# A change to a kernel

A Trainium2 kernel in raw Bass. Each change is traced through the code before it is run; then its result is given, and at the end why.

## The inputs

From the reference program:

~~~python
kernel_name = 'mk_adaln_attn_ffn_d1_seqx_r8_4bf9a1'
~~~

The reference program's inputs, by name, type and shape:

~~~text
x: float32 [4, 256, 256]
fside_BxSxS_0: float32 [4, 256, 256]
cond_512: float32 [4, 64]
L0_cond_w: float32 [256]
L0_cond_u: float32 [256]
L0_attn_Wq: float32 [2048, 256]
L0_attn_Wk: float32 [512, 256]
L0_attn_Wv: float32 [512, 256]
L0_attn_Wo: float32 [256, 2048]
L0_attn_q_scale: float32 [128]
L0_attn_k_scale: float32 [128]
L0_cond2_w: float32 [256]
L0_cond2_u: float32 [256]
L0_ffn_gate_w: float32 [64, 256]
L0_ffn_mask_up_w: float32 [8, 256, 8]
L0_ffn_gate_proj_w: float32 [8, 176, 256]
L0_ffn_up_proj_w: float32 [8, 176, 256]
L0_ffn_down_proj_w: float32 [8, 256, 176]
L0_ffn_inv_map: int32 [8, 8]
~~~

## The kernel

This version passes the check below. Parts that the changes do not touch are left out, as marked.

~~~python
from contextlib import ExitStack
import concourse.bass as bass
from concourse import mybir
ALU = mybir.AluOpType
ACT = mybir.ActivationFunctionType
F32 = mybir.dt.float32
F32R = mybir.dt.float32r
I32 = mybir.dt.int32
X = mybir.AxisListType.X
B, T, C = 4, 256, 256
NH, NKV, D = 16, 4, 128
REP = NH // NKV
G, GS, FI = 8, 8, 176
E = G * GS
TOPK = 8
P = 128
CH = C // P
NPAIR, PT_ = 2, 512
TPP = PT_ // P
FT = G * FI // P
EPS = 1e-6
NEG_BIG = -1.0e30
NSTAGE, NSLOT = 3, 5
KCAP = 30.0
ORDER = [("A", 0), ("D0", 3), ("L", 5), ("bg", 0), ("C", 1), ("D1", 3), ("N", 0), ("B", 0), ("X", 1), ("bg", 0),
         ("F", 5), ("S", 1), ("E", 4), ("rest", 0)]
def make_plan():
    plan = []
    def wkv(layer, b):
        return [("wkv", layer, b, k) for k in range(9)]
    def kv_k(p, half):
        t0 = 2 * half
        return [("K1", p, t0), ("K1", p, t0 + 1), ("K2", p, t0), ("K2", p, t0 + 1), ("K3", p, t0), ("K3", p, t0 + 1)]
    def kv_v(p, half):
        return [("V", p, 2 * half), ("V", p, 2 * half + 1)]
# ... lines 36 to 50 left out
        bg[21 + k // 2].append(s)
    for k, s in enumerate(wkv(2, 1)):
        bg[26 + k // 2].append(s)
    for k in range(8):
        bg[min(31 + k, 37)].append(("route", 0, k))
    for p in range(NPAIR):
        for g in range(1, NKV):
# ... lines 58 to 63 left out
    NI = 16 * NPAIR
# ... lines 65 to 77 left out
        for kind, back in ORDER:
# ... lines 79 to 98 left out
                plan.append((kind, m))
        assert not todo
        plan += late_k
    last = wkv(2, 2) + wkv(2, 3) + [("route", 1, k) for k in range(8)]
    NF = FT * NPAIR
    plan += [("split", "F", 0), ("split", "F", 1), ("split", "F", 2)]
    per = {m: [] for m in range(NF)}
# ... lines 106 to 121 left out
PLAN = make_plan()
BLOCKS = [s for s in PLAN if s[0] in ("R", "small", "split")]
BLOCK_NO = {s: n for n, s in enumerate(BLOCKS)}
SPLITS = [s for s in BLOCKS if s[0] in ("split", "small")]
SPLIT_NO = {s: n for n, s in enumerate(SPLITS)}
BLOCK_COLS = {"R": 4 * FI, "small": 256, "K": 1024, "V": 1024, "Q": 1024, "O": 1024, "F": 768}
PROJ_SPLITS = [s for s in SPLITS if s[0] == "split" and s[1] in "KVQ"]
def last_projection(s):
    if s[1] == "Q":
        return PROJ[("A", 4 * s[2] + 3)]
    return PROJ[("K1" if s[1] == "K" else "V", s[2], TPP - 1)]
def slot_of(s):
    if s[1] in "KVQ":
        return PROJ_SPLITS.index(s) % 3
    if s[1] == "O":
        return 3 + s[2] % 2
    return s[2] % NSLOT
def numbered(kinds):
    return {s: n for n, s in enumerate([s for s in PLAN if s[0] in kinds])}
TOK = numbered(("K1", "A"))
PROJ = {s: n for n, s in enumerate([s for s in PLAN if s[0] in ("K1", "A", "V", "R")
                                    or (s[0] == "route" and s[2] not in (2, 5))])}
PROJ_STEPS = list(PROJ)
WKV_CALL = {}
# ... lines 146 to 148 left out
TR_STEPS = [s for s in PLAN if s[0] in ("K3", "B", "D")]
TR = {s: n for n, s in enumerate(TR_STEPS)}
VNO = numbered(("V",))
RNO = numbered(("R",))
KNO = numbered(("K3",))
ROOT = numbered(("K2", "C"))
ND, NA, NPL = 22, 4, 3
def item(m):
    p, r = divmod(m, 16)
    g, t = divmod(r, 4)
    return p, g, t, t // 2, t % 2
def units_before(m):
    return m + m // 2
def unit_heads(ti, j):
    return range(REP) if ti == 0 else range(2 * j, 2 * j + 2)
# ... lines 164 to 167 left out
def program(nc, ins, out):
    ctx = ExitStack()
    with ctx:
        def sb(name, shape, dt=F32):
            return ctx.enter_context(nc.sbuf_tensor(name, shape, dt))
        def pb(name):
            return ctx.enter_context(nc.psum_tensor(name, [P, 512], F32))
        def sem(name):
            return ctx.enter_context(nc.semaphore(name))
        xT = sb("xT", [P, CH, B * T])
        fT = sb("fT", [P, CH, B * T])
        const = sb("const", [P, 128 + 256 + 1])
        ident, mask, iota = const[:, 0:128], const[:, 128:384], const[:, 384:385]
        vecs = sb("vecs", [P, 10])
        cond = sb("cond", [P, B, 64])
        imap = sb("imap", [E, E], I32)
        imapf = sb("imapf", [E, E])
# ... lines 185 to 192 left out
        WH = sb("WH", [P, NSLOT, 1024], F32R)
        WL = sb("WL", [P, NSLOT, 1024], F32R)
        GWH = sb("GWH", [P, CH, 128], F32R)
        GWL = sb("GWL", [P, CH, 128], F32R)
        IND = sb("IND", [64, FT * P], F32R)
        RH = sb("RH", [P, NPAIR, CH, PT_], F32R)
        RL = sb("RL", [P, NPAIR, CH, PT_], F32R)
        EK, EKV, EUK, EUF, NF, NB, DF, DB, SG = (sb(n, [P, CH, T]) for n in
                                                 ("EK", "EKV", "EUK", "EUF", "NF", "NB", "DF", "DB", "SG"))
        kT = sb("kT", [P, NKV, PT_])
        V = sb("V", [P, TPP, NKV * D])
        QS = sb("QS", [P, 2, REP * D])
        QT = sb("QT", [P, 2, REP, P])
        junk = sb("junk", [P, REP, D])
        NST = 8
        SS, VAR, LN, Y0, NA_, NB_, RQ = (sb(n, [P, NST, REP]) for n in ("SS", "VAR", "LN", "Y0", "NA_", "NB_", "RQ"))
        MX, NBI, RS, RI = (sb(n, [P, 4, REP]) for n in ("MX", "NBI", "RS", "RI"))
        PR = sb("PR", [P, 6, 512])
        PTS = sb("PTS", [P, 2, 2, REP, P])
        OH = sb("OH", [P, 1024], F32R)
        OL = sb("OL", [P, 1024], F32R)
        EXH = sb("EXH", [P, 2, FT * P], F32R)
        EXL = sb("EXL", [64, 2, FT * P], F32R)
        SX = sb("SX", [P, B * T], F32R)
        SCX = sb("SCX", [64, B * T], F32R)
        bmask = V[:, :, :].rearrange("p t n -> p (t n)").rearrange("p (c g d e) -> p c g d e", c=CH, g=G, d=2)
        mup = sb("mup", [P, CH, E])
        LT = EK[0:E, :, :].rearrange("p c n -> p (c n)")
        LG, SC, MR, FL = (x[:, h, :].rearrange("p (a n) -> p a n", a=TPP) for x in (EKV, EUK) for h in range(2))
        T8 = sb("T8", [P, TPP, 8])
        r4a, r4b, r4c = (sb(n, [P, TPP]) for n in ("r4a", "r4b", "r4c"))
        g8a, g8b = (sb(n, [P, TPP, G]) for n in ("g8a", "g8b"))
        ST = EUF[:, :, :].rearrange("p c n -> p (c n)").rearrange("p (a d e) -> p a d e", a=TPP, d=2)
        STS = sb("STS", [P, TPP, 64])
        OHs = OH[:, :].rearrange("p (h t) -> p h t", h=REP)
        OLs = OL[:, :].rearrange("p (h t) -> p h t", h=REP)
        acc = [pb("acc0"), pb("acc1")]
        proj = pb("proj")
# ... lines 231 to 237 left out
        proj_full tr_full tok_ready sumsq_done var_ready rs_act rq_ready kn_ready q_turned k_turned v_ready table_hi table_lo
        scores_full max_ready bias_ready exp_done rinv_ready p_ready pt_act pt_dve ov_full o_hi o_lo wo_done x1_ready
        gate_full up_full scal_full tanh_done gate_used up_used a_ready a_hi a_lo y_full result_ready
        rt_act rt_vec dve_link act_link pool_link""".split()
        s = {n: sem(n) for n in names}
        staged = [sem(f"staged{k}") for k in range(NSTAGE)]
        block = ctx.enter_context(nc.Block())
        def cols(b):
            return slice(b * T, (b + 1) * T)
        def wait_split(eng, step):
            eng.wait_ge(s["split_lo"], SPLIT_NO[step] + 1)
        def wait_r(eng, b, layer):
            eng.wait_ge(s["wkv_dve"], ND * (WKV_CALL[(layer, b)] + 1))
        def wait_proj_free(eng, step):
# ... lines 252 to 257 left out
            elif q[0] == "V":
                eng.wait_ge(s["v_ready"], VNO[q] + 1)
            elif q[0] == "R":
                eng.wait_ge(s["table_lo"], RNO[q] + 1)
            elif q[2] in (0, 3):
                eng.wait_ge(s["rt_act"], RT_ACT[q[2]] + 6 * q[1])
            else:
                eng.wait_ge(s["rt_vec"], RT_VEC[q[2]] + 6 * q[1])
        RT_ACT = {0: 1, 2: 2, 3: 3, 5: 4, 6: 5, 7: 6}
        RT_VEC = {1: 1, 2: 2, 4: 3, 5: 4, 6: 5, 7: 6}
        def wait_turned(eng, t):
            q = TR_STEPS[t]
            if q[0] == "K3":
                eng.wait_ge(s["k_turned"], KNO[q] + 1)
            elif q[0] == "B":
                eng.wait_ge(s["q_turned"], q[1] + 1)
            elif q[2] == 0:
                eng.wait_ge(s["pt_act"], q[1] + 1)
            else:
                eng.wait_ge(s["pt_dve"], q[1] // 2 + 1)
# ... lines 278 to 284 left out
        def _(sp):
            sp.dma_start(vecs[:], ins["vecs"]).then_inc(s["vecs_in"], 16)
            sp.dma_start(cond[:], ins["cond"]).then_inc(s["cond_in"], 16)
            sp.dma_start(fT[:, :, cols(0)], ins["fT"][:, :, cols(0)]).then_inc(s["side_in0"], 16)
            sp.dma_start(xT[:, :, cols(0)], ins["xT"][:, :, cols(0)]).then_inc(s["x_in0"], 16)
            sp.dma_start(const[:], ins["const"]).then_inc(s["consts_in"], 16)
            sp.dma_start(mup[:], ins["mup"]).then_inc(s["mup_in"], 16)
            def load(n):
                step = BLOCKS[n]
                if n >= NSTAGE:
                    old = BLOCKS[n - NSTAGE]
                    if old[0] == "R":
                        sp.wait_ge(s["proj_full"], PROJ[old] + 1)
                    else:
                        sp.wait_ge(s["split_lo"], SPLIT_NO[old] + 1)
                w = BLOCK_COLS[step[1] if step[0] == "split" else step[0]]
                if step[0] == "R":
                    src = ins["tables"][step[1]]
                elif step[0] == "small":
                    src = ins["gate"]
                elif step[1] == "F":
                    src = ins["ffn"][step[2] % FT]
                else:
                    src = {"K": ins["wk"], "V": ins["wv"], "Q": ins["wq"][step[2] % NKV],
                           "O": ins["wo"][step[2] % NKV]}[step[1]]
                sp.dma_start(stage[:, n % NSTAGE, 0:w], src).then_inc(staged[n % NSTAGE], 16)
            for n in range(3):
                load(n)
            sp.dma_start(fT[:, :, cols(1)], ins["fT"][:, :, cols(1)]).then_inc(s["side_in1"], 16)
            sp.dma_start(xT[:, :, cols(1)], ins["xT"][:, :, cols(1)]).then_inc(s["x_in1"], 16)
            sp.dma_start(imap[:], ins["imap"]).then_inc(s["imap_in"], 16)
            for n in range(3, 8):
                load(n)
            sp.dma_start(fT[:, :, cols(2)], ins["fT"][:, :, cols(2)]).then_inc(s["side_in2"], 16)
            sp.dma_start(xT[:, :, cols(2)], ins["xT"][:, :, cols(2)]).then_inc(s["x_in2"], 16)
            sp.dma_start(fT[:, :, cols(3)], ins["fT"][:, :, cols(3)]).then_inc(s["side_in3"], 16)
            sp.dma_start(xT[:, :, cols(3)], ins["xT"][:, :, cols(3)]).then_inc(s["x_in3"], 16)
            sp.dma_start(PR[0:64, 0:3, :].rearrange("p a n -> p (a n)")[:, 0:FT * P], ins["ind"]).then_inc(s["ind_in"], 16)
            for n in range(8, len(BLOCKS)):
                load(n)
            for p in range(NPAIR):
                sp.wait_ge(s["result_ready"], 2 * (p + 1))
                tok = slice(p * PT_, (p + 1) * PT_)
                sp.dma_start(out[:, :, tok], xT[:, :, tok]).then_inc(s["stores_done"], 16)
            sp.wait_ge(s["stores_done"], 16 * NPAIR)
        @block.gpsimd
        def _(pool):
            link = [0]
            def linked(i):
                link[0] += 1
                i.then_inc(s["pool_link"], 1)
                pool.wait_ge(s["pool_link"], link[0])
            linked(pool.memset(V[:], 0.0))
            pool.memset(STS[:], 0.0).then_inc(s["zeros_ready"], 1)
            pool.wait_ge(s["mup_in"], 16)
            for g in range(G):
                for dup in range(2):
                    i = pool.tensor_copy(bmask[:, :, g, dup, GS * g:GS * g + GS], mup[:, :, GS * g:GS * g + GS])
                    if g == G - 1 and dup == 1:
                        i.then_inc(s["bmask_ready"], 1)
            for st in PLAN:
                if st[0] == "small" or st[0] == "split":
                    n, blk = SPLIT_NO[st], BLOCK_NO[st]
                    src = stage[:, blk % NSTAGE, :]
                    pool.wait_ge(staged[blk % NSTAGE], 16 * (blk // NSTAGE + 1))
                    pool.wait_ge(s["split_hi"], n + 1)
                    if st[0] == "small":
                        w = CH * P
                        hi, lo = (x[:, :, :].rearrange("p c n -> p (c n)") for x in (GWH, GWL))
                    else:
                        w = BLOCK_COLS[st[1]]
                        hi, lo = WH[:, slot_of(st), 0:w], WL[:, slot_of(st), 0:w]
                    pool.tensor_tensor(lo, src[:, 0:w], hi.bitcast(F32), ALU.subtract).then_inc(s["split_lo"], 1)
                elif st[0] == "wkv":
                    _, L, b, k = st
                    w = WKV_CALL[(L, b)]
                    f = fT[:, :, cols(b)]
                    if k == 2:
                        pool.wait_ge(s["wkv_act"], NA * w + 2)
                        if w:
                            pool.wait_ge(s["wkv_dve"], ND * w)
                        pool.wait_ge(s[f"side_in{b}"], 16)
                        pool.tensor_tensor(EUF[:], EUK[:], f, ALU.mult).then_inc(s["wkv_pool"], 1)
                    if k == 3:
                        pool.wait_ge(s["wkv_pool"], NPL * w + 1)
                        pool.wait_ge(s["wkv_dve"], ND * w + 4)
                        pool.tensor_tensor(EUF[:], EUF[:], EKV[:], ALU.subtract).then_inc(s["wkv_pool"], 1)
                        pool.tensor_tensor(EUK[:], EUK[:], EK[:], ALU.subtract).then_inc(s["wkv_pool"], 1)
                elif st[0] == "S":
                    m = st[1]
                    p, g, t, bb, ti = item(m)
                    for j in range(ti + 1):
                        u = units_before(m) + j
                        hs = unit_heads(ti, j)
                        nh = len(hs)
                        pr = PR[:, u % 6, :].rearrange("p (h n) -> p h n", h=nh)
                        pool.wait_ge(s["rinv_ready"], u + 1)
                        pool.tensor_tensor(pr, pr, RI[:, m % 4, hs[0]:hs[0] + nh].rearrange("p (h o) -> p h o", o=1).broadcast_to([P, nh, 512 // nh]),
                                           ALU.mult).then_inc(s["p_ready"], 1)
                elif st[0] == "G":
                    f = st[1]
                    sl = slice(512 * (f % 2), 512 * (f % 2) + 512)
                    pool.wait_ge(s["a_hi"], f + 1)
                    pool.tensor_tensor(OL[:, sl], PR[:, 4 + f % 2, :], OH[:, sl].bitcast(F32),
                                       ALU.subtract).then_inc(s["a_lo"], 1)
        @block.scalar
        def _(act):
            def exp(o, i, **k):
                return nc.scalar.activation(o, i, ACT.Exp, **k)
# ... lines 394 to 400 left out
            for st in PLAN:
# ... lines 402 to 466 left out
                elif st[0] == "V":
                    act.wait_ge(s["proj_full"], PROJ[st] + 1)
                    if st[1] == 1:
                        act.wait_ge(s["ov_full"], 14 + (2 if st[2] >= 2 else 0))
                    nc.scalar.copy(V[:, st[2], :], proj[:]).then_inc(s["v_ready"], 1)
                elif st[0] == "R":
                    g = st[1]
                    act.wait_ge(s["proj_full"], PROJ[st] + 1)
                    nc.scalar.copy(EXH[:, :, g * FI:(g + 1) * FI], proj[:, 0:2 * FI].rearrange("p (a n) -> p a n", a=2)).then_inc(s["table_hi"], 1)
                elif st[0] == "B":
                    m, t = st[1], TR[st]
                    act.wait_ge(s["tr_full"], t + 1)
# ... lines 479 to 506 left out
                elif st[0] == "E":
# ... lines 508 to 510 left out
                    if m >= 2:
                        act.wait_ge(s["wo_done"], m // 2)
                    nc.scalar.copy(OHs[:, :, P * ti:P * ti + P], ov[:].rearrange("p (h n) -> p h n", h=REP)).then_inc(s["o_hi"], 1)
                elif st[0] == "route":
                    _, p, k = st
                    tok = slice(p * PT_, (p + 1) * PT_)
                    if k in (0, 3, 6, 7):
                        act.wait_ge(s["proj_full"], PROJ[st] + 1)
                    if k in (0, 3):
                        if k == 0 and p:
                            act.wait_ge(s["proj_full"], PROJ[("route", 0, 7)] + 1)
                        nc.scalar.copy(LT, proj[0:E, :]).then_inc(s["rt_act"], 1)
                    if k == 2:
                        act.wait_ge(s["rt_vec"], 6 * p + RT_VEC[1])
                        exp(LG, LG).then_inc(s["rt_act"], 1)
                    if k == 5:
                        act.wait_ge(s["rt_vec"], 6 * p + RT_VEC[4])
                        exp(MR, MR).then_inc(s["rt_act"], 1)
                    if k == 6:
                        nc.scalar.copy(SX[:, tok], proj[:]).then_inc(s["rt_act"], 1)
                    if k == 7:
                        nc.scalar.copy(SCX[:, tok], proj[0:64, :]).then_inc(s["rt_act"], 1)
                elif st[0] == "G":
                    f = st[1]
                    act.wait_ge(s["gate_full"], f + 1)
# ... lines 536 to 543 left out
                    else:
                        act.wait_ge(s["wo_done"], 16)
                    nc.scalar.copy(OH[:, 512 * (f % 2):512 * (f % 2) + 512], PR[:, 4 + f % 2, :]).then_inc(s["a_hi"], 1)
                if st == ("wkv", 1, 1, 8):
                    act.wait_ge(s["ind_in"], 16)
                    nc.scalar.copy(IND[:], PR[0:64, 0:3, :].rearrange("p a n -> p (a n)")[:, 0:FT * P]).then_inc(s["indicator_ready"], 1)
        @block.vector
        def _(dve):
            v = nc.vector
            link = [0]
            def linked(i):
                link[0] += 1
                i.then_inc(s["dve_link"], 1)
                dve.wait_ge(s["dve_link"], link[0])
# ... lines 558 to 570 left out
            def wkv(L, b, k):
                w = WKV_CALL[(L, b)]
                f = fT[:, :, cols(b)]
                n0 = ND * w
                def done(i):
                    i.then_inc(s["wkv_dve"], 1)
                def after(n):
                    dve.wait_ge(s["wkv_dve"], n0 + n)
                if k == 0:
                    dve.wait_ge(s[f"side_in{b}"], 16)
                    if w:
                        dve.wait_ge(s["wkv_dve"], n0)
                        dve.wait_ge(s["wkv_pool"], NPL * w)
                    if (L, b) == (2, 2):
                        dve.wait_ge(s["proj_full"], PROJ[("route", 0, 7)] + 1)
                    done(v.tensor_scalar(EK[:], f, KCAP, None, ALU.min))
                    for ch in range(CH):
                        done(v.tensor_scalar(EUK[:, ch, :], f[:, ch, :], vecs[:, 4 * (L - 1) + 2 + ch:4 * (L - 1) + 3 + ch], KCAP,
                                             ALU.add, ALU.min))
                elif k == 2:
                    dve.wait_ge(s["wkv_act"], NA * w + 1)
                    done(v.tensor_tensor(EKV[:], EK[:], f, ALU.mult))
                elif k in (3, 4):
                    after(4)
                    ch = k - 3
                    d = decay[:, L - 1, ch, b:b + 1].broadcast_to([P, T])
                    done(v.tensor_tensor_scan(NF[:, ch, :], d, EKV[:, ch, :], 0.0, ALU.mult, ALU.add))
                    done(v.tensor_tensor_scan(DF[:, ch, :], d, EK[:, ch, :], 0.0, ALU.mult, ALU.add))
                    done(v.tensor_tensor_scan(NB[:, ch, ::-1], d, EKV[:, ch, ::-1], 0.0, ALU.mult, ALU.add))
                    done(v.tensor_tensor_scan(DB[:, ch, ::-1], d, EK[:, ch, ::-1], 0.0, ALU.mult, ALU.add))
                elif k == 5:
                    after(12)
                    done(v.tensor_tensor(NF[:], NF[:], NB[:], ALU.add))
                    done(v.tensor_tensor(DF[:], DF[:], DB[:], ALU.add))
                    dve.wait_ge(s["wkv_pool"], NPL * w + 3)
                    after(13)
                    done(v.tensor_tensor(NF[:], NF[:], EUF[:], ALU.add))
                    after(14)
                    done(v.tensor_tensor(DF[:], DF[:], EUK[:], ALU.add))
                    after(16)
                    done(v.tensor_scalar(DF[:], DF[:], 1e-8, None, ALU.max))
                    dve.wait_ge(s["wkv_act"], NA * w + 3)
                    after(17)
                    done(v.scalar_tensor_tensor(out=DF[:], in0=SG[:], scalar=1.0, in1=DF[:], op0=ALU.add, op1=ALU.mult))
                elif k == 6:
                    after(18)
                    done(v.reciprocal(DF[:, 0, :], DF[:, 0, :]))
                    done(v.reciprocal(DF[:, 1, :], DF[:, 1, :]))
                    after(20)
                    done(v.scalar_tensor_tensor(out=NF[:], in0=NF[:], scalar=mix[:, b:b + 1], in1=DF[:], op0=ALU.mult, op1=ALU.mult))
                elif k == 8:
                    dve.wait_ge(s["wkv_act"], NA * w + 4)
                    hi = RH[:, b // 2, :, cols(b % 2)]
                    done(v.tensor_tensor(RL[:, b // 2, :, cols(b % 2)], NF[:], hi.bitcast(F32), ALU.subtract))
# ... lines 625 to 637 left out
            def refine(st):
                e = TOK[st]
                dve.wait_ge(s["rs_act"], e + 1)
                y, a, b_, r, var = (x[:, e % NST, :] for x in (Y0, NA_, NB_, RQ, VAR))
                linked(v.scalar_tensor_tensor(out=a, in0=y, scalar=-0.5, in1=var, op0=ALU.mult, op1=ALU.mult))
                linked(v.tensor_tensor(b_, a, y, ALU.mult))
                v.scalar_tensor_tensor(out=r, in0=b_, scalar=1.5, in1=y, op0=ALU.add, op1=ALU.mult).then_inc(s["rq_ready"], 1)
            def route(p, k):
                tok = slice(p * PT_, (p + 1) * PT_)
                def last(i):
                    i.then_inc(s["rt_vec"], 1)
                def spread(x, n):
                    return x.rearrange("p a (b o) -> p a b o", o=1).broadcast_to([P, TPP, G, n])
                def spread3(x):
                    return x.rearrange("p (a o) -> p a o", o=1).broadcast_to([P, TPP, E])
                pj = proj[:, 0:TPP * E].rearrange("p (a n) -> p a n", a=TPP)
                if k == 1:
                    dve.wait_ge(s["proj_full"], PROJ[("route", p, 1)] + 1)
                    linked(v.tensor_reduce(r4a[:], pj, X, ALU.max))
                    last(v.tensor_tensor(LG, pj, spread3(r4a[:]), ALU.subtract))
                elif k == 2:
                    dve.wait_ge(s["rt_act"], 6 * p + 2)
                    linked(v.tensor_reduce(r4b[:], LG, X, ALU.add))
                    linked(v.reciprocal(r4c[:], r4b[:]))
                    linked(v.tensor_tensor(SC, LG, spread3(r4c[:]), ALU.mult))
# ... lines 663 to 671 left out
                elif k == 4:
                    dve.wait_ge(s["proj_full"], PROJ[("route", p, 4)] + 1)
                    linked(v.tensor_copy(FL, pj))
                    linked(v.tensor_reduce(g8a[:], FL.rearrange("p a (g j) -> p a g j", g=G), X, ALU.add))
                    linked(v.tensor_copy(STS[:, :, 0:G], g8a[:]))
                    linked(v.tensor_copy(STS[:, :, 32:32 + G], g8a[:]))
                    linked(v.tensor_scalar(MR, FL, 0.0, -1e9, ALU.is_equal, ALU.mult))
                    linked(v.tensor_tensor(MR, MR, FL, ALU.add))
                    m4 = MR.rearrange("p a (g j) -> p a g j", g=G)
                    linked(v.tensor_reduce(g8b[:], m4, X, ALU.max))
                    last(v.tensor_tensor(m4, m4, spread(g8b[:], GS), ALU.subtract))
                elif k == 5:
                    dve.wait_ge(s["rt_act"], 6 * p + 4)
                    m4 = MR.rearrange("p a (g j) -> p a g j", g=G)
                    linked(v.tensor_reduce(g8a[:], m4, X, ALU.add))
                    linked(v.reciprocal(g8b[:], g8a[:]))
                    linked(v.tensor_tensor(FL.rearrange("p a (g j) -> p a g j", g=G), m4, spread(g8b[:], GS), ALU.mult))
                    linked(v.tensor_copy(ST[:, :, 0, :], FL))
                    last(v.tensor_copy(ST[:, :, 1, :], FL))
                elif k == 6:
                    dve.wait_ge(s["rt_act"], 6 * p + 5)
                    last(v.tensor_tensor(SX[64:128, tok], proj[64:128, :], SX[64:128, tok].bitcast(F32), ALU.subtract))
                elif k == 7:
                    dve.wait_ge(s["rt_act"], 6 * p + 6)
                    last(v.tensor_tensor(SCX[32:64, tok], proj[32:64, :], SCX[32:64, tok].bitcast(F32), ALU.subtract))
            for st in PLAN:
                if st[0] == "wkv":
# ... lines 699 to 701 left out
                elif st[0] == "K2":
# ... lines 703 to 707 left out
                    v.tensor_tensor(qs, qs, RQ[:, e % NST, :].rearrange("p (h o) -> p h o", o=1).broadcast_to([P, REP, D]),
                                    ALU.mult).then_inc(s["kn_ready"], 1)
                elif st[0] == "R":
                    g = st[1]
                    dve.wait_ge(s["table_hi"], RNO[st] + 1)
                    v.tensor_tensor(EXL[:, :, g * FI:(g + 1) * FI], proj[0:64, 0:2 * FI].rearrange("p (a n) -> p a n", a=2),
                                    EXH[0:64, :, g * FI:(g + 1) * FI].bitcast(F32), ALU.subtract).then_inc(s["table_lo"], 1)
                elif st[0] == "C":
                    m = st[1]
                    p, g, t, bb, ti = item(m)
# ... lines 718 to 794 left out
        def _(pe):
            mm, tp = nc.tensor.matmul, nc.tensor.transpose
            def three(o, lh, ll, rh, rl, first, last):
                mm(o, lh, rh, start=first, stop=False, skip_group_check=True)
                mm(o, lh, rl, start=False, stop=False, skip_group_check=True)
                return mm(o, ll, rh, start=False, stop=last, skip_group_check=True)
            def wblock(st, lo, hi):
                return WH[:, slot_of(st), lo:hi], WL[:, slot_of(st), lo:hi]
            def project(st, p, t, wst):
                wait_split(pe, wst)
                wait_r(pe, 2 * p + t // 2, 1)
                wait_proj_free(pe, st)
                for ch in range(CH):
                    a = [x[:, p, ch, P * t:P * t + P] for x in (RH, RL)]
                    w = wblock(wst, 512 * ch, 512 * ch + 512)
                    i = three(proj[:], a[0], a[1], w[0], w[1], ch == 0, ch == CH - 1)
                i.then_inc(s["proj_full"], 1)
            def turn(st, blocks):
                t = TR[st]
                if t >= 2:
                    wait_turned(pe, t - 2)
                for k, x in enumerate(blocks):
                    i = tp(tr[t % 2][:, P * k:P * k + P], x, ident)
                i.then_inc(s["tr_full"], 1)
            pe.wait_ge(s["consts_in"], 16)
            for st in PLAN:
# ... lines 821 to 898 left out
                elif st[0] == "route":
# ... lines 900 to 906 left out
                        for ch in range(CH):
                            i = three(proj[:], GWH[:, ch, :], GWL[:, ch, :], RH[:, p, ch, :], RL[:, p, ch, :], ch == 0, ch == CH - 1)
                    elif k == 1:
                        pe.wait_ge(s["rt_act"], 6 * p + 1)
                        for t in range(TPP):
                            i = tp(proj[:, E * t:E * t + E], LT[:, P * t:P * t + P], ident[0:E, 0:E])
                    elif k == 3:
                        pe.wait_ge(s["rt_vec"], 6 * p + RT_VEC[2])
                        for t in range(TPP):
                            i = tp(proj[0:E, P * t:P * t + P], SC[:, t, :], ident)
                    elif k == 4:
                        pe.wait_ge(s["rt_act"], 6 * p + 3)
                        pe.wait_ge(s["onehot_ready"], 1)
                        for t in range(TPP):
                            i = mm(proj[:, E * t:E * t + E], LT[:, P * t:P * t + P], onehot[:], start=True, stop=True)
                    elif k == 6:
                        pe.wait_ge(s["rt_vec"], 6 * p + RT_VEC[5])
                        for t in range(TPP):
                            i = tp(proj[:, P * t:P * t + P], ST[:, t, :, :].rearrange("p d e -> p (d e)"), ident)
                    elif k == 7:
                        pe.wait_ge(s["zeros_ready"], 1)
                        for t in range(TPP):
                            i = tp(proj[0:64, P * t:P * t + P], STS[:, t, :], ident)
                    i.then_inc(s["proj_full"], 1)
                elif st[0] == "G":
                    f = st[1]
# ... lines 933 to 935 left out
                    wait_r(pe, 2 * p + 1, 2)
                    tok = slice(p * PT_, (p + 1) * PT_)
                    mcols = slice(P * m, P * m + P)
                    for a, bank in ((0, sc[f % 2]), (1, tr[f % 2])):
                        if a == 0:
                            if f >= 2:
                                pe.wait_ge(s["gate_used"], f - 1)
# ... lines 943 to 950 left out
                            w = wblock(wst, 256 * a + P * ch, 256 * a + P * ch + P)
                            three(bank[:], w[0], w[1], RH[:, p, ch, :], RL[:, p, ch, :], ch == 0, False)
                        if a == 0:
                            pe.wait_ge(s["rt_vec"], 6 * p + 5)
                            if f == 0:
                                pe.wait_ge(s["table_lo"], G)
                        mm(bank[:], EXH[:, a, mcols], SX[:, tok], start=False, stop=False, skip_group_check=True)
                        i = mm(bank[:], EXL[:, a, mcols], SX[0:64, tok], start=False, stop=True, skip_group_check=True)
                        i.then_inc(s["gate_full" if a == 0 else "up_full"], 1)
                    if f:
                        pe.wait_ge(s["a_ready"], f)
                    else:
                        pe.wait_ge(s["o_lo"], 32)
                        pe.wait_ge(s["indicator_ready"], 1)
                    pe.wait_ge(s["rt_vec"], 6 * p + 6)
                    mm(ov[:], IND[:, mcols], SCX[:, tok], start=True, stop=True).then_inc(s["scal_full"], 1)
                elif st[0] == "Y":
                    f = st[1]
# ... lines 969 to 980 left out
def kernel(**inputs):
# ... lines 982 to 984 left out
    def chunked(w):
        return np.ascontiguousarray(w.T.reshape(CH, P, -1).transpose(1, 0, 2))
# ... lines 987 to 993 left out
    cv += [i["L0_attn_q_scale"].reshape(P, 1), i["L0_attn_k_scale"].reshape(P, 1)]
    a["vecs"] = np.ascontiguousarray(np.concatenate(cv, axis=1))
    tri = np.where(np.arange(P)[None, :] <= np.arange(P)[:, None], 0.0, NEG_BIG).astype(f32)
    a["const"] = np.concatenate([np.eye(P, dtype=f32), np.zeros((P, P), f32), tri, np.arange(P, dtype=f32)[:, None]], axis=1)
    ind = np.zeros((64, FT * P), f32)
    for g in range(G):
        ind[g, g * FI:(g + 1) * FI] = 1.0
        ind[32 + g, g * FI:(g + 1) * FI] = 1.0
# ... lines 1002 to 1018 left out
    arrays, ins = {}, {}
    for name, x in a.items():
        arrays[f"in_{name}"] = x
        ins[name] = nc.dram_tensor(f"in_{name}", x.shape, mybir.dt.from_np(x.dtype), kind="ExternalInput").ap()
    out = nc.dram_tensor("out_0", (P, CH, B * T), F32, kind="ExternalOutput").ap()
# ... lines 1024 to 1028 left out
~~~

## The check

Each version is built for the chip and then run in the instruction-level simulator with its race detector on. The run must end, and the outputs must be finite and agree with the reference within bounds. A version can fail by a data race, a semaphore race, a deadlock, NaN or inf, wrong values, a read of memory that it has not written, or a refusal by the build. The simulator fills memory that was never written with NaN and refuses most reads of bytes that still belong to an earlier tile.

## Change 1, to the kernel above

~~~diff
--- before.py
+++ after.py
@@ -22,6 +22,10 @@
 NEG_BIG = -1.0e30
 NSTAGE, NSLOT = 3, 5
 KCAP = 30.0
+SECOND = 5 * P
+HALF_COLS = 6 * P
+def table_col(g):
+    return g * FI - SECOND * (g // 4)
 ORDER = [("A", 0), ("D0", 3), ("L", 5), ("bg", 0), ("C", 1), ("D1", 3), ("N", 0), ("B", 0), ("X", 1), ("bg", 0),
          ("F", 5), ("S", 1), ("E", 4), ("rest", 0)]
 def make_plan():
@@ -51,7 +55,7 @@
         bg[21 + k // 2].append(s)
     for k, s in enumerate(wkv(2, 1)):
         bg[26 + k // 2].append(s)
-    for k in range(8):
+    for k in range(9):
         bg[min(31 + k, 37)].append(("route", 0, k))
     for p in range(NPAIR):
         for g in range(1, NKV):
@@ -99,7 +103,7 @@
                 plan.append((kind, m))
         assert not todo
         plan += late_k
-    last = wkv(2, 2) + wkv(2, 3) + [("route", 1, k) for k in range(8)]
+    last = wkv(2, 2) + wkv(2, 3) + [("route", 1, k) for k in range(9)]
     NF = FT * NPAIR
     plan += [("split", "F", 0), ("split", "F", 1), ("split", "F", 2)]
     per = {m: [] for m in range(NF)}
@@ -176,8 +180,9 @@
             return ctx.enter_context(nc.semaphore(name))
         xT = sb("xT", [P, CH, B * T])
         fT = sb("fT", [P, CH, B * T])
-        const = sb("const", [P, 128 + 256 + 1])
+        const = sb("const", [P, 128 + 256 + 3])
         ident, mask, iota = const[:, 0:128], const[:, 128:384], const[:, 384:385]
+        table_rest, soft_rest = const[:, 385:386], const[:, 386:387]
         vecs = sb("vecs", [P, 10])
         cond = sb("cond", [P, B, 64])
         imap = sb("imap", [E, E], I32)
@@ -194,7 +199,7 @@
         WL = sb("WL", [P, NSLOT, 1024], F32R)
         GWH = sb("GWH", [P, CH, 128], F32R)
         GWL = sb("GWL", [P, CH, 128], F32R)
-        IND = sb("IND", [64, FT * P], F32R)
+        IND = sb("IND", [P, FT * P], F32R)
         RH = sb("RH", [P, NPAIR, CH, PT_], F32R)
         RL = sb("RL", [P, NPAIR, CH, PT_], F32R)
         EK, EKV, EUK, EUF, NF, NB, DF, DB, SG = (sb(n, [P, CH, T]) for n in
@@ -211,19 +216,18 @@
         PTS = sb("PTS", [P, 2, 2, REP, P])
         OH = sb("OH", [P, 1024], F32R)
         OL = sb("OL", [P, 1024], F32R)
-        EXH = sb("EXH", [P, 2, FT * P], F32R)
-        EXL = sb("EXL", [64, 2, FT * P], F32R)
-        SX = sb("SX", [P, B * T], F32R)
-        SCX = sb("SCX", [64, B * T], F32R)
-        bmask = V[:, :, :].rearrange("p t n -> p (t n)").rearrange("p (c g d e) -> p c g d e", c=CH, g=G, d=2)
+        EX = sb("EX", [P, 2, 2, HALF_COLS], F32R)
+        SX = sb("SX", [P, 2, B * T], F32R)
+        SCX = sb("SCX", [P, B * T], F32R)
+        bmask = V[:, :, :].rearrange("p t n -> p (t n)").rearrange("p (c g d e) -> p c g d e", c=CH, g=G, d=16)
         mup = sb("mup", [P, CH, E])
         LT = EK[0:E, :, :].rearrange("p c n -> p (c n)")
         LG, SC, MR, FL = (x[:, h, :].rearrange("p (a n) -> p a n", a=TPP) for x in (EKV, EUK) for h in range(2))
         T8 = sb("T8", [P, TPP, 8])
         r4a, r4b, r4c = (sb(n, [P, TPP]) for n in ("r4a", "r4b", "r4c"))
         g8a, g8b = (sb(n, [P, TPP, G]) for n in ("g8a", "g8b"))
-        ST = EUF[:, :, :].rearrange("p c n -> p (c n)").rearrange("p (a d e) -> p a d e", a=TPP, d=2)
-        STS = sb("STS", [P, TPP, 64])
+        ST = sb("ST", [P, TPP, 2, 4, 4, GS])
+        STS = sb("STS", [P, TPP, P])
         OHs = OH[:, :].rearrange("p (h t) -> p h t", h=REP)
         OLs = OL[:, :].rearrange("p (h t) -> p h t", h=REP)
         acc = [pb("acc0"), pb("acc1")]
@@ -238,7 +242,7 @@
         proj_full tr_full tok_ready sumsq_done var_ready rs_act rq_ready kn_ready q_turned k_turned v_ready table_hi table_lo
         scores_full max_ready bias_ready exp_done rinv_ready p_ready pt_act pt_dve ov_full o_hi o_lo wo_done x1_ready
         gate_full up_full scal_full tanh_done gate_used up_used a_ready a_hi a_lo y_full result_ready
-        rt_act rt_vec dve_link act_link pool_link""".split()
+        soft_copied rt_act rt_vec dve_link act_link pool_link""".split()
         s = {n: sem(n) for n in names}
         staged = [sem(f"staged{k}") for k in range(NSTAGE)]
         block = ctx.enter_context(nc.Block())
@@ -260,11 +264,11 @@
             elif q[0] == "R":
                 eng.wait_ge(s["table_lo"], RNO[q] + 1)
             elif q[2] in (0, 3):
-                eng.wait_ge(s["rt_act"], RT_ACT[q[2]] + 6 * q[1])
+                eng.wait_ge(s["rt_act"], RT_ACT[q[2]] + 7 * q[1])
             else:
-                eng.wait_ge(s["rt_vec"], RT_VEC[q[2]] + 6 * q[1])
-        RT_ACT = {0: 1, 2: 2, 3: 3, 5: 4, 6: 5, 7: 6}
-        RT_VEC = {1: 1, 2: 2, 4: 3, 5: 4, 6: 5, 7: 6}
+                eng.wait_ge(s["rt_vec"], RT_VEC[q[2]] + 7 * q[1])
+        RT_ACT = {0: 1, 2: 2, 3: 3, 5: 4, 6: 5, 7: 6, 8: 7}
+        RT_VEC = {1: 1, 2: 2, 4: 3, 5: 4, 6: 5, 7: 6, 8: 7}
         def wait_turned(eng, t):
             q = TR_STEPS[t]
             if q[0] == "K3":
@@ -319,7 +323,7 @@
             sp.dma_start(xT[:, :, cols(2)], ins["xT"][:, :, cols(2)]).then_inc(s["x_in2"], 16)
             sp.dma_start(fT[:, :, cols(3)], ins["fT"][:, :, cols(3)]).then_inc(s["side_in3"], 16)
             sp.dma_start(xT[:, :, cols(3)], ins["xT"][:, :, cols(3)]).then_inc(s["x_in3"], 16)
-            sp.dma_start(PR[0:64, 0:3, :].rearrange("p a n -> p (a n)")[:, 0:FT * P], ins["ind"]).then_inc(s["ind_in"], 16)
+            sp.dma_start(PR[:, 0:3, :].rearrange("p a n -> p (a n)")[:, 0:FT * P], ins["ind"]).then_inc(s["ind_in"], 16)
             for n in range(8, len(BLOCKS)):
                 load(n)
             for p in range(NPAIR):
@@ -335,13 +339,15 @@
                 i.then_inc(s["pool_link"], 1)
                 pool.wait_ge(s["pool_link"], link[0])
             linked(pool.memset(V[:], 0.0))
-            pool.memset(STS[:], 0.0).then_inc(s["zeros_ready"], 1)
             pool.wait_ge(s["mup_in"], 16)
             for g in range(G):
-                for dup in range(2):
-                    i = pool.tensor_copy(bmask[:, :, g, dup, GS * g:GS * g + GS], mup[:, :, GS * g:GS * g + GS])
-                    if g == G - 1 and dup == 1:
-                        i.then_inc(s["bmask_ready"], 1)
+                i = pool.tensor_copy(bmask[:, :, g, 4 * (g % 4):4 * (g % 4) + 3, :],
+                                     mup[:, :, GS * g:GS * g + GS].rearrange("p c (o e) -> p c o e", o=1).broadcast_to([P, CH, 3, GS]))
+            i.then_inc(s["bmask_ready"], 1)
+            pool.memset(STS[:], 0.0).then_inc(s["zeros_ready"], 1)
+            pool.memset(ST[:], 0.0).then_inc(s["zeros_ready"], 1)
+            pool.memset(EX[:, 0, :, HALF_COLS - 64:], 0.0).then_inc(s["zeros_ready"], 1)
+            pool.memset(EX[:, 1, :, 0:64], 0.0).then_inc(s["zeros_ready"], 1)
             for st in PLAN:
                 if st[0] == "small" or st[0] == "split":
                     n, blk = SPLIT_NO[st], BLOCK_NO[st]
@@ -472,7 +478,7 @@
                 elif st[0] == "R":
                     g = st[1]
                     act.wait_ge(s["proj_full"], PROJ[st] + 1)
-                    nc.scalar.copy(EXH[:, :, g * FI:(g + 1) * FI], proj[:, 0:2 * FI].rearrange("p (a n) -> p a n", a=2)).then_inc(s["table_hi"], 1)
+                    nc.scalar.copy(EX[:, g // 4, :, table_col(g):table_col(g) + FI], proj[:, 0:2 * FI].rearrange("p (a n) -> p a n", a=2)).then_inc(s["table_hi"], 1)
                 elif st[0] == "B":
                     m, t = st[1], TR[st]
                     act.wait_ge(s["tr_full"], t + 1)
@@ -514,22 +520,22 @@
                 elif st[0] == "route":
                     _, p, k = st
                     tok = slice(p * PT_, (p + 1) * PT_)
-                    if k in (0, 3, 6, 7):
+                    if k in (0, 3, 6, 7, 8):
                         act.wait_ge(s["proj_full"], PROJ[st] + 1)
                     if k in (0, 3):
                         if k == 0 and p:
-                            act.wait_ge(s["proj_full"], PROJ[("route", 0, 7)] + 1)
+                            act.wait_ge(s["proj_full"], PROJ[("route", 0, 8)] + 1)
                         nc.scalar.copy(LT, proj[0:E, :]).then_inc(s["rt_act"], 1)
                     if k == 2:
-                        act.wait_ge(s["rt_vec"], 6 * p + RT_VEC[1])
+                        act.wait_ge(s["rt_vec"], 7 * p + RT_VEC[1])
                         exp(LG, LG).then_inc(s["rt_act"], 1)
                     if k == 5:
-                        act.wait_ge(s["rt_vec"], 6 * p + RT_VEC[4])
+                        act.wait_ge(s["rt_vec"], 7 * p + RT_VEC[4])
                         exp(MR, MR).then_inc(s["rt_act"], 1)
-                    if k == 6:
-                        nc.scalar.copy(SX[:, tok], proj[:]).then_inc(s["rt_act"], 1)
-                    if k == 7:
-                        nc.scalar.copy(SCX[:, tok], proj[0:64, :]).then_inc(s["rt_act"], 1)
+                    if k in (6, 7):
+                        nc.scalar.copy(SX[:, k - 6, tok], proj[:]).then_inc(s["rt_act"], 1)
+                    if k == 8:
+                        nc.scalar.copy(SCX[:, tok], proj[:]).then_inc(s["rt_act"], 1)
                 elif st[0] == "G":
                     f = st[1]
                     act.wait_ge(s["gate_full"], f + 1)
@@ -546,7 +552,7 @@
                     nc.scalar.copy(OH[:, 512 * (f % 2):512 * (f % 2) + 512], PR[:, 4 + f % 2, :]).then_inc(s["a_hi"], 1)
                 if st == ("wkv", 1, 1, 8):
                     act.wait_ge(s["ind_in"], 16)
-                    nc.scalar.copy(IND[:], PR[0:64, 0:3, :].rearrange("p a n -> p (a n)")[:, 0:FT * P]).then_inc(s["indicator_ready"], 1)
+                    nc.scalar.copy(IND[:], PR[:, 0:3, :].rearrange("p a n -> p (a n)")[:, 0:FT * P]).then_inc(s["indicator_ready"], 1)
         @block.vector
         def _(dve):
             v = nc.vector
@@ -582,7 +588,7 @@
                         dve.wait_ge(s["wkv_dve"], n0)
                         dve.wait_ge(s["wkv_pool"], NPL * w)
                     if (L, b) == (2, 2):
-                        dve.wait_ge(s["proj_full"], PROJ[("route", 0, 7)] + 1)
+                        dve.wait_ge(s["proj_full"], PROJ[("route", 0, 8)] + 1)
                     done(v.tensor_scalar(EK[:], f, KCAP, None, ALU.min))
                     for ch in range(CH):
                         done(v.tensor_scalar(EUK[:, ch, :], f[:, ch, :], vecs[:, 4 * (L - 1) + 2 + ch:4 * (L - 1) + 3 + ch], KCAP,
@@ -656,7 +662,7 @@
                     linked(v.tensor_reduce(r4a[:], pj, X, ALU.max))
                     last(v.tensor_tensor(LG, pj, spread3(r4a[:]), ALU.subtract))
                 elif k == 2:
-                    dve.wait_ge(s["rt_act"], 6 * p + 2)
+                    dve.wait_ge(s["rt_act"], 7 * p + 2)
                     linked(v.tensor_reduce(r4b[:], LG, X, ALU.add))
                     linked(v.reciprocal(r4c[:], r4b[:]))
                     linked(v.tensor_tensor(SC, LG, spread3(r4c[:]), ALU.mult))
@@ -673,6 +679,7 @@
                     dve.wait_ge(s["proj_full"], PROJ[("route", p, 4)] + 1)
                     linked(v.tensor_copy(FL, pj))
                     linked(v.tensor_reduce(g8a[:], FL.rearrange("p a (g j) -> p a g j", g=G), X, ALU.add))
+                    dve.wait_ge(s["zeros_ready"], 4)
                     linked(v.tensor_copy(STS[:, :, 0:G], g8a[:]))
                     linked(v.tensor_copy(STS[:, :, 32:32 + G], g8a[:]))
                     linked(v.tensor_scalar(MR, FL, 0.0, -1e9, ALU.is_equal, ALU.mult))
@@ -681,18 +688,23 @@
                     linked(v.tensor_reduce(g8b[:], m4, X, ALU.max))
                     last(v.tensor_tensor(m4, m4, spread(g8b[:], GS), ALU.subtract))
                 elif k == 5:
-                    dve.wait_ge(s["rt_act"], 6 * p + 4)
+                    dve.wait_ge(s["rt_act"], 7 * p + 4)
                     m4 = MR.rearrange("p a (g j) -> p a g j", g=G)
                     linked(v.tensor_reduce(g8a[:], m4, X, ALU.add))
                     linked(v.reciprocal(g8b[:], g8a[:]))
                     linked(v.tensor_tensor(FL.rearrange("p a (g j) -> p a g j", g=G), m4, spread(g8b[:], GS), ALU.mult))
-                    linked(v.tensor_copy(ST[:, :, 0, :], FL))
-                    last(v.tensor_copy(ST[:, :, 1, :], FL))
-                elif k == 6:
-                    dve.wait_ge(s["rt_act"], 6 * p + 5)
-                    last(v.tensor_tensor(SX[64:128, tok], proj[64:128, :], SX[64:128, tok].bitcast(F32), ALU.subtract))
-                elif k == 7:
-                    dve.wait_ge(s["rt_act"], 6 * p + 6)
+                    fl = FL.rearrange("p a (g j) -> p a g j", g=G)
+                    for copy in range(3):
+                        i = v.tensor_copy(ST[:, :, :, :, copy, :].rearrange("p a h g j -> p a (h g) j"), fl)
+                        i.then_inc(s["soft_copied"], 1)
+                    dve.wait_ge(s["soft_copied"], 3 * (p + 1))
+                    last(v.tensor_copy(r4a[:], r4b[:]))
+                elif k in (6, 7):
+                    dve.wait_ge(s["rt_act"], 7 * p + k - 1)
+                    sx = SX[:, k - 6, tok]
+                    last(v.scalar_tensor_tensor(out=sx, in0=sx.bitcast(F32), scalar=soft_rest, in1=proj[:], op0=ALU.mult, op1=ALU.add))
+                elif k == 8:
+                    dve.wait_ge(s["rt_act"], 7 * p + 7)
                     last(v.tensor_tensor(SCX[32:64, tok], proj[32:64, :], SCX[32:64, tok].bitcast(F32), ALU.subtract))
             for st in PLAN:
                 if st[0] == "wkv":
@@ -710,8 +722,11 @@
                 elif st[0] == "R":
                     g = st[1]
                     dve.wait_ge(s["table_hi"], RNO[st] + 1)
-                    v.tensor_tensor(EXL[:, :, g * FI:(g + 1) * FI], proj[0:64, 0:2 * FI].rearrange("p (a n) -> p a n", a=2),
-                                    EXH[0:64, :, g * FI:(g + 1) * FI].bitcast(F32), ALU.subtract).then_inc(s["table_lo"], 1)
+                    if RNO[st] == 0:
+                        dve.wait_ge(s["consts_in"], 16)
+                    ex = EX[:, g // 4, :, table_col(g):table_col(g) + FI]
+                    v.scalar_tensor_tensor(out=ex, in0=ex.bitcast(F32), scalar=table_rest, in1=proj[:, 0:2 * FI].rearrange("p (a n) -> p a n", a=2),
+                                           op0=ALU.mult, op1=ALU.add).then_inc(s["table_lo"], 1)
                 elif st[0] == "C":
                     m = st[1]
                     p, g, t, bb, ti = item(m)
@@ -907,26 +922,25 @@
                         for ch in range(CH):
                             i = three(proj[:], GWH[:, ch, :], GWL[:, ch, :], RH[:, p, ch, :], RL[:, p, ch, :], ch == 0, ch == CH - 1)
                     elif k == 1:
-                        pe.wait_ge(s["rt_act"], 6 * p + 1)
+                        pe.wait_ge(s["rt_act"], 7 * p + 1)
                         for t in range(TPP):
                             i = tp(proj[:, E * t:E * t + E], LT[:, P * t:P * t + P], ident[0:E, 0:E])
                     elif k == 3:
-                        pe.wait_ge(s["rt_vec"], 6 * p + RT_VEC[2])
+                        pe.wait_ge(s["rt_vec"], 7 * p + RT_VEC[2])
                         for t in range(TPP):
                             i = tp(proj[0:E, P * t:P * t + P], SC[:, t, :], ident)
                     elif k == 4:
-                        pe.wait_ge(s["rt_act"], 6 * p + 3)
+                        pe.wait_ge(s["rt_act"], 7 * p + 3)
                         pe.wait_ge(s["onehot_ready"], 1)
                         for t in range(TPP):
                             i = mm(proj[:, E * t:E * t + E], LT[:, P * t:P * t + P], onehot[:], start=True, stop=True)
-                    elif k == 6:
-                        pe.wait_ge(s["rt_vec"], 6 * p + RT_VEC[5])
+                    elif k in (6, 7):
+                        pe.wait_ge(s["rt_vec"], 7 * p + RT_VEC[5])
                         for t in range(TPP):
-                            i = tp(proj[:, P * t:P * t + P], ST[:, t, :, :].rearrange("p d e -> p (d e)"), ident)
-                    elif k == 7:
-                        pe.wait_ge(s["zeros_ready"], 1)
+                            i = tp(proj[:, P * t:P * t + P], ST[:, t, k - 6, :, :, :].rearrange("p g d e -> p (g d e)"), ident)
+                    elif k == 8:
                         for t in range(TPP):
-                            i = tp(proj[0:64, P * t:P * t + P], STS[:, t, :], ident)
+                            i = tp(proj[:, P * t:P * t + P], STS[:, t, :], ident)
                     i.then_inc(s["proj_full"], 1)
                 elif st[0] == "G":
                     f = st[1]
@@ -936,6 +950,9 @@
                     wait_r(pe, 2 * p + 1, 2)
                     tok = slice(p * PT_, (p + 1) * PT_)
                     mcols = slice(P * m, P * m + P)
+                    halves = [(0, P * m)] if m < 5 else [(1, P * m - SECOND)]
+                    if m == 5:
+                        halves.insert(0, (0, P * m))
                     for a, bank in ((0, sc[f % 2]), (1, tr[f % 2])):
                         if a == 0:
                             if f >= 2:
@@ -951,18 +968,19 @@
                             w = wblock(wst, 256 * a + P * ch, 256 * a + P * ch + P)
                             three(bank[:], w[0], w[1], RH[:, p, ch, :], RL[:, p, ch, :], ch == 0, False)
                         if a == 0:
-                            pe.wait_ge(s["rt_vec"], 6 * p + 5)
+                            pe.wait_ge(s["rt_vec"], 7 * p + 6)
                             if f == 0:
                                 pe.wait_ge(s["table_lo"], G)
-                        mm(bank[:], EXH[:, a, mcols], SX[:, tok], start=False, stop=False, skip_group_check=True)
-                        i = mm(bank[:], EXL[:, a, mcols], SX[0:64, tok], start=False, stop=True, skip_group_check=True)
+                                pe.wait_ge(s["zeros_ready"], 4)
+                        for h, c0 in halves:
+                            i = mm(bank[:], EX[:, h, a, c0:c0 + P], SX[:, h, tok], start=False, stop=(h, c0) == halves[-1], skip_group_check=True)
                         i.then_inc(s["gate_full" if a == 0 else "up_full"], 1)
                     if f:
                         pe.wait_ge(s["a_ready"], f)
                     else:
                         pe.wait_ge(s["o_lo"], 32)
                         pe.wait_ge(s["indicator_ready"], 1)
-                    pe.wait_ge(s["rt_vec"], 6 * p + 6)
+                    pe.wait_ge(s["rt_vec"], 7 * p + 7)
                     mm(ov[:], IND[:, mcols], SCX[:, tok], start=True, stop=True).then_inc(s["scal_full"], 1)
                 elif st[0] == "Y":
                     f = st[1]
@@ -994,8 +1012,10 @@
     cv += [i["L0_attn_q_scale"].reshape(P, 1), i["L0_attn_k_scale"].reshape(P, 1)]
     a["vecs"] = np.ascontiguousarray(np.concatenate(cv, axis=1))
     tri = np.where(np.arange(P)[None, :] <= np.arange(P)[:, None], 0.0, NEG_BIG).astype(f32)
-    a["const"] = np.concatenate([np.eye(P, dtype=f32), np.zeros((P, P), f32), tri, np.arange(P, dtype=f32)[:, None]], axis=1)
-    ind = np.zeros((64, FT * P), f32)
+    a["const"] = np.concatenate([np.eye(P, dtype=f32), np.zeros((P, P), f32), tri, np.arange(P, dtype=f32)[:, None],
+                                 np.where(np.arange(P) % 32 // GS == 2, -1.0, 0.0).astype(f32)[:, None],
+                                 np.where(np.arange(P) % 32 // GS == 1, -1.0, 0.0).astype(f32)[:, None]], axis=1)
+    ind = np.zeros((P, FT * P), f32)
     for g in range(G):
         ind[g, g * FI:(g + 1) * FI] = 1.0
         ind[32 + g, g * FI:(g + 1) * FI] = 1.0
~~~

### Trace

1. The hunks, in order.
- Constants: `SECOND = 640`, `HALF_COLS = 768`, `table_col(g)`.
- Plan: both pairs get route steps k = 0..8.
- Tiles: `const` has 387 columns with `table_rest` and `soft_rest`. `IND` has 128 partitions. `EXH`/`EXL` become `EX[P,2,2,768]`. `SX` gains a half axis and `SCX` has 128 partitions. `bmask` has d=16. `ST` has its own buffer and `STS` is 128 wide.
- Semaphores: `soft_copied` is new, `RT_ACT` and `RT_VEC` gain entry 8, and strides go from 6 to 7.
- SP: the `ind` DMA covers 128 partitions of `PR`.
- Pool: eight mask copies, then four memsets on `zeros_ready`.
- ACT: table copies into `EX`, SX copies at k = 6 and 7, SCX copy at k = 8, full `IND` copy.
- DVE: waits, three ST copies, and in-place `scalar_tensor_tensor` for `SX` and `EX`.
- PE: transposes for k = 6, 7, 8, and the G matmuls over `halves`.
- Host: two const columns and a taller `ind`.

2. Space per partition. Old `EXH`+`EXL`+`SX`+`SCX` is 11264+11264+4096+4096 = 30720 B. New `EX`+`SX`+`SCX` is 12288+8192+4096 = 24576 B. `ST` adds 4096, `STS` adds 1024, `const` adds 8. The net is -1016 B. `IND` keeps its bytes, since partitions cost nothing extra. Space closes.

3. Table columns. g = 0..3 gives 0, 176, 352, 528, ending at 704. g = 4..7 gives 64, 240, 416, 592, ending at 768. The memsets clear 704:768 of half 0 and 0:64 of half 1, so they are disjoint from every ACT copy and every column has a writer. Reads: m=0 takes half 0 columns 0:128, m=4 takes 512:640, m=5 takes half 0 640:768 and half 1 0:128, and m=10 takes half 1 640:768. Global column 704 is zero in half 0 and column 64 (g=4) in half 1. This agrees.

4. Mask rows. 2·8·16·8 = 2048 elements equals `V`'s 4·512. Group g occupies slots 4(g%4) to +2, so rows 32(g%4)+8·copy+j; the other rows are zero from the linked `pool.memset(V[:], 0.0)`. The broadcast source is [P,2,3,8], as is the destination. Does the single increment cover eight copies? The Trainium skill states that each Q7 core starts N+1 after finishing its share of N, and completion needs all eight cores, so the last copy's completion covers the earlier ones. The PE lines that read `bmask` are left out; a (d e) block is still 128 wide.

5. Hi and lo parts. ACT writes rounded `proj` into all 128 rows of `ex`; DVE waits `table_hi`, then computes `ex*table_rest + proj`. `table_rest` is -1 at copy 2, so table copies are hi, hi, lo. `soft_rest` is -1 at copy 1, so soft copies are hi, lo, hi. The sum is hi·hi + hi·lo + lo·hi, the three terms of the old form. Copy 3 is zero on both sides. Rows of other groups are zero in that column's table, so they add nothing. Signs hold: proj minus hi is lo.

6. Operand legality. The new DVE instruction has one PSUM tensor (`proj`), one SBUF tensor, and an SBUF [P,1] scalar, all starting at partition 0. The Trainium skill allows one PSUM tensor input on VectorE, so this holds. Input and output in place are the same pattern, element for element. Scalars: `consts_in` is awaited at RNO 0, before either column is read.

7. Is the const layout aligned with the slices? 128 + 128 + 128 + 1 + 1 + 1 = 387; column 385 is the copy-2 vector and 386 the copy-1 vector, matching `table_rest` and `soft_rest`.

8. Route counts. ACT increments at k = 0, 2, 3, 5, 6, 7, 8: seven. For p=1 at k=6, ACT's completion makes 12; DVE waits 7+5 = 12. At k=7 it waits 13, at k=8 it waits 14. The printed `RT_VEC` map has increments at 1, 2, 4, 5, 6, 7, 8: seven. PE at k=6 waits 7p+4, after ST. G waits 7p+6, both SX halves finished, and `IND` waits 7p+7. `wait_proj_free` uses the maps with stride 7; its middle lines are left out.

9. ST signalling. Could the rt_vec increment precede the three copies? Each increments `soft_copied`; DVE waits 3(p+1), then issues the `r4a` copy carrying `last`. So k=5's count follows all three. `r4b` was written by the linked reduce of k=2. The earlier `r4a` read was signalled and passed through ACT's k=2 exp before DVE went on. In the next pair `r4a` is rewritten only after `proj_full` of route(1,1), which is later in PE order than route(0,6), itself past RT_VEC[5].

10. ST shape. Fixing `copy` leaves strides h=128, g=32, which merge into (h g) with step 32 and count 8; `fl` is [P,4,8,8]. The transpose input `ST[:, t, k-6]` is 128 contiguous columns in (g d e) order, matching `EX` rows.

11. The removed PE wait. k=8 reads `STS` without its own `zeros_ready` wait. DVE waits for 4 at k=4 before its linked copies, and PE's k=6 wait on `rt_vec` 7p+4 comes after those. Closed in both pairs. All four increments are Pool's and waiters ask for 4, so no partial count can satisfy them. The `EX` zeros are read under `pe.wait_ge(s["zeros_ready"], 4)` at f=0.

12. Reuse across pairs. Pair 1 writes `STS` after `proj_full` for route(1,4), and `ST` after that too; PE has by then completed pair 0's transposes, as matmuls complete in order. `ST` no longer shares `EUF`, which removes a hazard. LT reuse and wkv(2,2) now wait for route(0,8).

13. SCX and IND. `STS` columns 0:8 and 32:40 are filled, the rest zero, so all 128 rows of `SCX` are finite; DVE corrects 32:64. `IND` rows 64..127 are zero from the host. The `PR` DMA widens partitions only; ACT awaits `ind_in` before reading. Some `PR` writers are left out, but the same columns were already in use.

14. G accumulation. The projections' `three` ends with last=False; one or two `start=False` matmuls follow, and `stop` is true on the last half. Stationary is [128,128], moving [128,512], output one bank. `i` is the final one, so the increment is on the last matmul.

15. Plan. Does the extra step deadlock? `last` grows from 26 to 27 items; the distribution is in left-out lines. Pair 1's route must precede f=11 in PE order; nothing printed contradicts it. The Pool memset on an F32R tile is another item the Trainium skill does not decide.

16. Forecast: a pass. The riskiest new access is PE's read of `EX` at m=5, across two halves with memset margins; `pe.wait_ge(s["zeros_ready"], 4)` with the `table_lo` wait closes it. The residual risks are the hidden distribution of `last` and the F32R memset.

Verdict before the run: it passes the check (chance of passing: 84 in 100).

### Result

The version was refused by the build.

~~~text
AssertionError: memset: ap has dtype dt.float32r, which MEMSET cannot write (the compiler back end fails NEFF generation with NCC_IXCG864, an ISA check); memset a float32 bitcast of the access pattern instead, ap.bitcast(dt.float32), which fills it with the constant's float32 bits (a float32r matmul truncates the low 12 mantissa bits of whatever the tile holds)
  line 1044, in kernel: program(nc, ins, out)
  line 334, in program: @block.gpsimd
  line 349, in _: pool.memset(EX[:, 0, :, HALF_COLS - 64:], 0.0).then_inc(s["zeros_ready"], 1)
~~~

## Trying a fix

Step 15 left this open as "the Pool memset on an F32R tile". The message's line 349 is the memset of `EX[:, 0, :, HALF_COLS - 64:]`; `EX` is declared F32R. The next line, on `EX[:, 1, :, 0:64]`, has the same slip. Both need a float32 bitcast of the written pattern.

~~~diff
--- before.py
+++ after.py
@@ -347,6 +347,6 @@
             pool.memset(STS[:], 0.0).then_inc(s["zeros_ready"], 1)
             pool.memset(ST[:], 0.0).then_inc(s["zeros_ready"], 1)
-            pool.memset(EX[:, 0, :, HALF_COLS - 64:], 0.0).then_inc(s["zeros_ready"], 1)
-            pool.memset(EX[:, 1, :, 0:64], 0.0).then_inc(s["zeros_ready"], 1)
+            pool.memset(EX[:, 0, :, HALF_COLS - 64:].bitcast(F32), 0.0).then_inc(s["zeros_ready"], 1)
+            pool.memset(EX[:, 1, :, 0:64].bitcast(F32), 0.0).then_inc(s["zeros_ready"], 1)
             for st in PLAN:
                 if st[0] == "small" or st[0] == "split":
~~~

Both memsets then write float32, and zero has no low mantissa bits to lose. Shapes, counts and the four `zeros_ready` increments stay. `STS` and `ST` are float32 already. The build or the run may now reach a second fault: a check that a float32r matmul operand was written as float32r, the four-step access patterns of the `ST` copies, or an ordering slip in left-out lines. These weigh moderately against a pass. Chance of passing: 66 in 100.

The patched version passed the check.

The pass confirms that the two bitcasts close the refusal, and that the second faults which the forecast feared, a check on matmul operands among them, do not show. The patched version was not run on a chip. The patch cures the fault for the check and gives up nothing: the same bytes are cleared, with the same four increments. Neither bitcast was tested alone, but before the patch each of the two lines wrote `EX` at its declared dtype.

## Why change 1 failed

The deciding rule, which comes from the build's message, is that a memset may not write a float32r access pattern; a slice carries the dtype its tile was declared with. Before the change the printed memsets wrote only `V` and `STS`, which take the default `dt=F32` of `sb`, and the printed writes to F32R tiles were copies and subtractions. The old `EXH` and `EXL` had no margins to clear.

On a chip. The build refuses this version, so no program exists and nothing reaches a chip.

The trace in hindsight. Step 15 met the deciding place and set it aside as undecided. Step 16 listed it as a residual risk yet forecast a pass. Step 6, on operand legality, examined only the new DVE instruction and not the three new memsets, of `ST` and of the two margins of `EX`.

The printed code gave a warning. The two `EX` lines are the first printed memsets with an F32R output, in a change whose printed DVE reads of F32R tiles are all cast with `bitcast(F32)`. The printed lines do not state the rule itself, so they support a suspicion and not a certainty.

Step 2's sum recounts to -1016 B. Step 9 rests on the explicit `soft_copied` wait, which covers all three ST copies, and step 14 places the increment on the last matmul. Both hold, and the patched version passed with those lines unchanged.

To carry over. When a change adds a memset, check the dtype of the tile as declared: a float32r access pattern is refused by the build, and a float32 bitcast of the same pattern is an accepted form.
